# A change to a kernel

A Trainium2 kernel in raw Bass. Each change is traced through the code before it is run; then its result is given, and at the end why.

## The inputs

From the reference program:

~~~python
kernel_name = 'mk_conv_preact_d2_conv_nhwc64_85dc10'
_drawn_inputs = setup_inputs
def setup_inputs(seed: int = 0):
    np.random.seed(seed)
    _w = jnp.asarray
    def _rec_inputs():
        import jax
        import jax.numpy as jnp
        _gk = jax.random.key(seed)
        x = -0.000125 + 0.9999 * jax.random.normal(jax.random.fold_in(_gk, 1), (8, 256, 256, 64), jnp.float32)
        return x
    x = _rec_inputs()
    def _L0_conv_setup():
        import jax, jax.numpy as jnp
        import numpy as np
        MODES = 16
        DIMS = 2
        WIDTH = 64
        key = jax.random.key(seed)
        k1, k2, k3, k4 = jax.random.split(key, 4)
        scale = 1.0 / (np.sqrt(2.0) * WIDTH * WIDTH)
        bound = np.sqrt(1.0 / WIDTH)
        x = jax.random.normal(k1, (8, 256, 256, WIDTH), dtype=jnp.float32)
        conv = scale * jax.random.normal(k2, (2, MODES, MODES, WIDTH, WIDTH), dtype=jnp.float32)
        skip_kernel = jax.random.uniform(k3, (WIDTH, WIDTH), minval=-bound, maxval=bound, dtype=jnp.float32)
        skip_bias = jax.random.uniform(k4, (WIDTH,), minval=-bound, maxval=bound, dtype=jnp.float32)
        return {'x': x, 'conv': conv, 'skip_kernel': skip_kernel, 'skip_bias': skip_bias}
    _L0_conv_all = _L0_conv_setup()
    _L0_conv_in = {k: v for k, v in _L0_conv_all.items() if k in ('conv', 'skip_kernel', 'skip_bias', )}
    del _L0_conv_all
    def _L1_conv_setup():
        import jax, jax.numpy as jnp
        import numpy as np
        def _complex_matmul_2d(a, w):
            wr, wi = (w[..., 0], w[..., 1])
            ar, ai = (jnp.real(a), jnp.imag(a))
            out_r = jnp.einsum('bixy,ioxy->boxy', ar, wr) - jnp.einsum('bixy,ioxy->boxy', ai, wi)
            out_i = jnp.einsum('bixy,ioxy->boxy', ai, wr) + jnp.einsum('bixy,ioxy->boxy', ar, wi)
            return out_r + 1j * out_i
        key = jax.random.key(seed)
        ks = jax.random.split(key, 5)
        B, M, N, C, NM = (16, 256, 256, 64, 32)
        x = jax.random.normal(ks[0], (B, M, N, C), dtype=jnp.float32)
        fw_scale = 1.0 / (C * C) ** 0.5 * 0.5
        fw1 = jax.random.normal(ks[1], (C, C, NM, NM, 2), dtype=jnp.float32) * fw_scale
        fw2 = jax.random.normal(ks[2], (C, C, NM, NM, 2), dtype=jnp.float32) * fw_scale
        W = jax.random.normal(ks[3], (C, C), dtype=jnp.float32) * (1.0 / C ** 0.5)
        b = jnp.zeros((C,), dtype=jnp.float32)
        return {'x': x, 'fw1': fw1, 'fw2': fw2, 'W': W, 'b': b}
    _L1_conv_all = _L1_conv_setup()
    _L1_conv_in = {k: v for k, v in _L1_conv_all.items() if k in ('fw1', 'fw2', 'W', 'b', )}
    del _L1_conv_all
    return {
        "x": x,
        "L0_conv_conv": _L0_conv_in["conv"],
        "L0_conv_skip_kernel": _L0_conv_in["skip_kernel"],
        "L0_conv_skip_bias": _L0_conv_in["skip_bias"],
        "L1_conv_fw1": _L1_conv_in["fw1"],
        "L1_conv_fw2": _L1_conv_in["fw2"],
        "L1_conv_W": _L1_conv_in["W"],
        "L1_conv_b": _L1_conv_in["b"],
    }
def setup_inputs(seed=0):
    import zlib
    import numpy as np
    out = dict(_drawn_inputs(seed))
    spreads = {'L1_conv_b': (0.0, 0.1)}
    factors = {'L0_conv_conv': 200.0, 'L1_conv_fw1': 200.0, 'L1_conv_fw2': 200.0, 'L1_conv_W': 200.0}
    for name, (base, spread) in spreads.items():
        noise = np.random.default_rng([zlib.crc32(name.encode()), seed]).standard_normal(out[name].shape)
        drawn = base * np.exp(spread * noise) if base else spread * noise
        out[name] = jnp.asarray(drawn.astype(out[name].dtype))
    for name, factor in factors.items():
        out[name] = (out[name] * factor).astype(out[name].dtype)
    return out
~~~

## The kernel

This version passes the check below. Parts that the changes do not touch are left out, as marked.

~~~python
from contextlib import ExitStack
import numpy as np
import concourse.bass as bass
from concourse import mybir
F32 = mybir.dt.float32
F16 = mybir.dt.float16
ALU = mybir.AluOpType
ACT = mybir.ActivationFunctionType
AX = mybir.AxisListType
N = 256
C = 64
P = 128
HALVES = N // P
K0 = 16
# ... lines 15 to 25 stand in the diff
        self.nc, self.stack = nc, ExitStack()
    def sb(self, name, shape, dt=F32):
        return self.stack.enter_context(self.nc.sbuf_tensor(name, shape, dt))
    def ps(self, name, shape, dt=F32):
        return self.stack.enter_context(self.nc.psum_tensor(name, shape, dt))
    def sem(self, name):
        return self.stack.enter_context(self.nc.semaphore(name))
    def __enter__(self):
        return self
    def __exit__(self, *e):
        return self.stack.__exit__(*e)
def load_constants(nc, pairs):
    with Memory(nc) as m:
        landed = m.sem("constants_landed")
        with nc.Block() as block:
            @block.sync
            def _(sp):
# ... lines 43 to 245 stand in the diff
    return fw.rearrange("i o x y r -> i o (x y r)")[:, :, bass.ds(at, KC * 2 * K1)]
def norm_0(nc, B, gram, apply, modes_x, planes_d, x1_modes, fw, fw_first, w):
    MODES = K0 * K0
    MC = 64
    MB = 32
    XB = 8
    xm = x1_modes
    with Memory(nc) as m:
        products = m.sb("products", [P, B, C])
        scratch = m.sb("scratch", [P, B, C])
        sums = m.sb("sums", [P, 2, B])
        means = m.sb("means", [P, 2, B])
        var = m.sb("var", [P, B])
# ... lines 259 to 312 left out
        block = m.stack.enter_context(nc.Block())
# ... lines 314 to 324 left out
        def _(sp):
            for b in range(B):
                sp.dma_start(xm[0:C, b, :, :, :], modes_x[b]).then_inc(modes_landed, 16)
                sp.dma_start(xm[C:, b, 0:K0, :, :], modes_x[b, :, 0:K0]).then_inc(modes_landed, 16)
# ... lines 329 to 353 left out
        def _(pool):
            nc.gpsimd.memset(zeros[:, :], 0.0).then_inc(zeroed, 1)
            pool.wait_ge(zeroed, 1)
            for d, other in ((slice(0, C), slice(C, P)), (slice(C, P), slice(0, C))):
                nc.gpsimd.memset(apply[d, :, :, other], 0.0).then_inc(zeroed, 1)
            pool.wait_ge(zeroed, 3)
            for part in range(2):
                for g in range(2):
                    pool.dma_start(planes_d[:, part, g, K0:K1, COS_0:ROWS, :].rearrange("b y k c -> b y (k c)"),
                                   zeros[:, :]).then_inc(zeros_stored, 16)
            for t in range(6):
                pool.wait_ge(plane_taken, 2 * (t + 1))
                high, low = plane_slots(t)
                nc.gpsimd.tensor_tensor(low, planes[t % 2][:, :, :], high, ALU.subtract).then_inc(plane_split, 1)
            pool.wait_ge(zeros_stored, 16 * 4)
        @block.scalar
        def _(act):
            for n in range(2):
                act.wait_ge(var_ready, n + 1)
                nc.scalar.activation(std[0:P >> n, :], var[0:P >> n, :], ACT.Sqrt).then_inc(std_ready, 1)
                if n == 1:
                    act.wait_ge(centered, 1)
                    for b in range(1, B, 2):
                        v = xm[0:C, b, :, :, :].rearrange("p x r y -> p (x r y)")
                        nc.scalar.activation(v, v, ACT.Copy, scale=rstd[0:C, b:b + 1]).then_inc(x1_ready[1], 1)
                    break
                def high(t):
                    nc.scalar.activation(xm_parts[t % 2][:, 0, :], piece(t), ACT.Copy, scale=1 / 16).then_inc(xm_high, 1)
# ... lines 382 to 384 left out
                for t in range(PIECES):
                    act.wait_ge(U_ready, t + 1)
                    nc.scalar.activation(piece(t), ps_apply[t % 2][0:C, :], ACT.Copy).then_inc(U_taken, 1)
                    if t + 2 < PIECES:
                        high(t + 2)
                for t in range(6):
# ... lines 391 to 393 left out
                    for dst in (plane_slots(t)[0], planes[t % 2][:, :, :]):
                        nc.scalar.activation(dst, ps_plane[t % 2][0:B * K0, :, :], ACT.Copy).then_inc(plane_taken, 1)
        @block.vector
        def _(dve):
            count = [0]
            def step(ins):
                count[0] += 1
                ins.then_inc(chain, 1)
                dve.wait_ge(chain, count[0])
            def norm(n, rows):
# ... lines 404 to 407 left out
                nc.vector.tensor_scalar(var[0:rows, :], var[0:rows, :], 0.0, EPS, ALU.max, ALU.add).then_inc(var_ready, 1)
# ... lines 409 to 414 left out
                nc.vector.scalar_tensor_tensor(out=shift[0:rows, :], in0=means[0:rows, 0, :], scalar=-1.0,
                                               in1=rstd[0:rows, :], op0=ALU.mult, op1=ALU.mult).then_inc(shift_ready, 1)
# ... lines 417 to 425 left out
            nc.vector.tensor_scalar(sums[:, 0, :], xm[:, :, 0, 0, 0], 1 / N, None, ALU.mult).then_inc(sums_ready, 1)
# ... lines 427 to 431 left out
            for b in range(B):
                for d in range(2):
                    rows = slice(d * C, (d + 1) * C)
# ... lines 435 to 442 left out
            for d in range(2):
                rows = slice(d * C, (d + 1) * C)
# ... lines 445 to 447 left out
            dve.sem_inc(input_ready, 1)
# ... lines 449 to 452 left out
            for d in halves:
                nc.vector.scalar_tensor_tensor(out=apply[d, :, 1, d], in0=A[d, :, :], scalar=16.0,
                                               in1=apply[d, :, 0, d], op0=ALU.mult,
                                               op1=ALU.subtract).then_inc(apply_ready, 1)
            dve.wait_ge(GA_ready, 1)
            nc.vector.tensor_tensor(scratch[0:C, :, :].rearrange("p b c -> p (b c)"), ps_products[0:C, 0:B * C],
                                    A[0:C, :, :].rearrange("p b c -> p (b c)"), ALU.mult).then_inc(AGA_ready, 1)
            for t in range(BANKS):
                for n in pieces_of(t):
                    dve.wait_ge(xm_high, n + 1)
                    v = xm_parts[n % 2]
                    nc.vector.scalar_tensor_tensor(out=v[:, 1, :], in0=piece(n), scalar=1 / 16, in1=v[:, 0, :],
                                                   op0=ALU.mult, op1=ALU.subtract).then_inc(xm_split, 1)
                dve.wait_ge(mix_ready, t + 1)
                v = ps_mix[t % 2][0:C, 0:MB * 2 * B].rearrange("p (k r b) -> p k r b", r=2, b=B)
                for r in range(2):
                    for x0 in range(MB // K0):
                        modes = v[:, x0 * K0:(x0 + 1) * K0, r, :].rearrange("p k b -> p b k")
# ... lines 471 to 475 left out
            dve.sem_inc(S_ready, 1)
# ... lines 477 to 499 left out
            nc.vector.tensor_scalar(sums[0:C, 0, :], xm[0:C, :, 0, 0, 0], 1 / N, None, ALU.mult).then_inc(sums_ready, 1)
# ... lines 501 to 509 left out
        def _(pe):
# ... lines 511 to 559 left out
            for t in range(6):
# ... lines 561 to 563 left out
                r, eye = ((0, "eye"), (1, "eye"), (0, "minus_eye"))[plane]
# ... lines 565 to 572 left out
def mixing_1(nc, B, x1_modes, fw, fw_first, mixed):
    SL = 2
    MG = K1 // 4
    R = 2 * 2 * B
    with Memory(nc) as m:
# ... lines 578 to 581 left out
        ps = [[m.ps(f"mix_ps{i}{h}", [P, MG // 2, 2 * C]) for h in range(2)] for i in range(2)]
        landed = [m.sem(f"fw_landed{i}") for i in range(SL)]
# ... lines 584 to 590 left out
        block = m.stack.enter_context(nc.Block())
        TURN = 8
# ... lines 593 to 595 left out
        def _(sp):
            def load(t, i):
                at = sp.snap((t * (TURN // KC) + i) * (KC * 2 * K1))
                sp.wait_ge(ready, t * TURN + (i + 1) * KC)
                for f in range(2):
                    sp.dma_start(fw_slot(weights[i % SL], f), fw_chunk(fw[f], at)).then_inc(landed[i % SL], 16)
            sp.sem_inc(landed[0], 32)
            with sp.Fori(0, K1 // TURN - 1) as t:
                for i in range(TURN // KC):
                    load(t, i + 1)
            for i in range(TURN // KC - 1):
                at = (K1 - TURN + (i + 1) * KC) * 2 * K1
                sp.wait_ge(ready, K1 - TURN + (i + 2) * KC)
                for f in range(2):
                    slot = (i + 1) % SL
                    sp.dma_start(fw_slot(weights[slot], f), fw_chunk(fw[f], at)).then_inc(landed[slot], 16)
# ... lines 612 to 678 left out
        def _(dve):
            dve.sem_inc(taken_high, 2)
            with dve.Fori(0, K1 // TURN) as t:
                for i in range(TURN):
                    x = t * TURN + i
                    dve.wait_ge(ready, x + 1 + AHEAD)
                    dve.wait_ge(stored[i % 2], t * (128 * TURN // 2) + 128 * (i // 2) + 1)
                    for rows in quadrants():
                        last = nc.vector.tensor_copy(out[i % 2][rows, MG // 2:, :], ps[i % 2][1][rows, :, :])
                    last.then_inc(taken_high, 1)
PROJECT_SCALE = 1.0 / (N * float(np.sqrt(np.float32(N * (N // 2 + 1)))))
def project_1(nc, B, mixed, planes_d, w):
    Q = K1 // 4 + 1
    STEP = 3
    STEPS = 2 * Q // STEP
    LOADS = 4
    STORES = 11
    with Memory(nc) as m:
# ... lines 697 to 699 left out
        turned = [m.sb(f"turned{i}", [P, STEP, P]) for i in range(2)]
# ... lines 701 to 704 left out
        landed = [m.sem(f"raw_landed{i}") for i in range(2)]
        combined = m.sem("combined")
        summed = m.sem("summed")
        turn_ready = m.sem("turn_ready")
        turn_taken = m.sem("turn_taken")
# ... lines 710 to 713 left out
        block = m.stack.enter_context(nc.Block())
# ... lines 715 to 752 left out
        def _(dve):
# ... lines 754 to 777 left out
            for b in range(B):
                for s in range(STEPS):
                    n = b * STEPS + s
                    dve.wait_ge(out_high, n + 1)
                    high, low = out_slots(b, s)
                    for g in range(2):
                        last = nc.vector.scalar_tensor_tensor(out=low[:, g], in0=ps_out[n % 4][:, :, g, :],
# ... lines 785 to 792 left out
        def _(pe):
            def turn(n):
                b, s = divmod(n, STEPS)
                if s == 0:
                    pe.wait_ge(summed, 2 * (b + 1))
                if n >= 2:
                    pe.wait_ge(turn_taken, n - 1)
                for j in range(STEP):
                    h, q = divmod(s * STEP + j, Q)
                    last = nc.tensor.transpose(ps_turn[n % 2][:, j, :],
                                               GH[b % 2][:, q, h, :, :].rearrange("p r c -> p (r c)"), w["eye"][:, :])
                last.then_inc(turn_ready, 1)
            turn(0)
            for n in range(B * STEPS):
# ... lines 807 to 811 left out
                for j in range(STEP):
                    h = (n % STEPS * STEP + j) // Q
                    first = n % STEPS == 0 and j == 0
# ... lines 815 to 817 left out
                        nc.tensor.matmul(ps_out[n % 4][:, 0, 0, :], w["eye"][0:1, :], w["bias_n"][0:1, :],
                                         start=False, stop=True)
                last.then_inc(out_ready, 1)
        @block.scalar
        def _(act):
            def take_turn(n):
                act.wait_ge(turn_ready, n + 1)
                if n >= 2:
                    act.wait_ge(out_ready, n - 1)
                nc.scalar.activation(turned[n % 2][:, :, :], ps_turn[n % 2][:, :, :], ACT.Copy).then_inc(turn_taken, 1)
            take_turn(0)
            for n in range(B * STEPS):
                b, s = divmod(n, STEPS)
                if n + 1 < B * STEPS:
                    take_turn(n + 1)
                if b >= 2 and s == 0:
                    act.wait_ge(stored[b % 2], 16 * STORES * (b // 2))
                act.wait_ge(out_ready, n + 1)
                nc.scalar.activation(out_slots(b, s)[0], ps_out[n % 4][:, :, :, :].rearrange("p j g c -> p g j c"),
                                     ACT.Copy, scale=PROJECT_SCALE).then_inc(out_high, 1)
# ... lines 838 to 844 left out
WB = 128
# ... lines 846 to 848 left out
UW = 8
# ... lines 850 to 857 left out
def pass_2(nc, B, x, y, apply, planes, w):
    with Memory(nc) as m:
# ... lines 860 to 864 left out
        turned = [m.sb(f"x_turned{i}", [P, 2, UW // 2, P], F16) for i in range(2)]
# ... lines 866 to 877 left out
        turn_ready = m.sem("x_turn_ready")
# ... lines 879 to 885 left out
        block = m.stack.enter_context(nc.Block())
# ... lines 887 to 894 left out
        def _(sp):
            def load(b, ch):
                wq, hh = chunk_at(ch)
                sp.wait_ge(turn_ready, (b * CHUNKS + ch + 1) * UNITS)
# ... lines 899 to 905 left out
            def fill_tiles(b, t):
                sp.wait_ge(col_taken, group_number(b, t, GROUPS_2 - 1) + 3)
                high, low, zero = high_tile[t], low_tile[t], tile_0[t]
# ... lines 909 to 911 left out
            def image(b, last):
                for ch in range(CHUNKS):
                    wq, hh = chunk_at(ch)
# ... lines 915 to 928 left out
            for i in range(Y_SLOTS):
                sp.sem_inc(y_stored[i], 1)
# ... lines 931 to 942 left out
        def _(act):
            def columns(b, t, g):
                act.wait_ge(col_ready, group_number(b, t, g) + 1)
                nc.scalar.activation(columns_of(high_tile[t], g), ps_col[g % 2][:, :, :], ACT.Copy,
                                     scale=1 / 16).then_inc(col_high, 1)
            def split(b, u):
                act.wait_ge(turn_ready, b * U + u + 1 + X_SLOTS * UNITS)
                act.wait_ge(y_ready, b * U + u + 1)
                nc.scalar.activation(turned[u % 2][:, 0, :, :], ps_turn[u % 2][:, :, :], ACT.Copy).then_inc(turn_high, 1)
            def image(b, last):
                for u in range(U):
# ... lines 954 to 959 left out
                    nc.scalar.activation(relu[u % 2][:, :, :], ps_wave[u % 2][:, :, :], ACT.Relu,
                                         scale=1 / 16).then_inc(relu_ready, 1)
                    if group_of(u):
                        ahead, t, g = group_of(u)
# ... lines 964 to 967 left out
            act.sem_inc(relu_ready, 2)
# ... lines 969 to 975 left out
        def _(dve):
            dve.sem_inc(col_taken, 2)
            dve.sem_inc(turn_split, 2)
            dve.sem_inc(y_done, 2)
            def columns(b, t, g):
                dve.wait_ge(col_high, group_number(b, t, g) + 1)
                nc.vector.scalar_tensor_tensor(out=columns_of(low_tile[t], g)[0:ROWS], in0=ps_col[g % 2][0:ROWS, :, :],
                                               scalar=1 / 16, in1=columns_of(high_tile[t], g)[0:ROWS],
                                               op0=ALU.mult, op1=ALU.subtract).then_inc(col_taken, 1)
            def split(b, u):
                dve.wait_ge(turn_high, b * U + u + 1)
                v = turned[u % 2]
                nc.vector.tensor_tensor(v[:, 1, :, :], ps_turn[u % 2][:, :, :], v[:, 0, :, :],
                                        ALU.subtract).then_inc(turn_split, 1)
            def image(b, last):
                for u in range(U):
# ... lines 992 to 996 left out
                    if group_of(u):
                        ahead, t, g = group_of(u)
# ... lines 999 to 1006 left out
                    nc.vector.scalar_tensor_tensor(out=y_out[ch % Y_SLOTS][:, j * UW:(j + 1) * UW, :]
# ... lines 1008 to 1010 left out
                                                   op0=ALU.mult, op1=ALU.add).then_inc(y_done, 1)
# ... lines 1012 to 1018 left out
        def _(pe):
            pe.sem_inc(turn_ready, X_SLOTS * UNITS)
            pe.sem_inc(y_ready, 2)
            def turn(b, u):
                ch, j = divmod(u, UNITS)
                if j == 0:
                    pe.wait_ge(x_landed[ch % X_SLOTS], 16 * (b * (CHUNKS // X_SLOTS) + ch // X_SLOTS + 1))
                pe.wait_ge(turn_split, b * U + u + 1)
                for k in range(UW // 2):
                    at = j * UW + 2 * k
                    last = nc.tensor.transpose(ps_turn[u % 2][:, k, :], x_in[ch % X_SLOTS][:, at:at + 2, :]
                                               .rearrange("p w c -> p (w c)"), w["eye"][:, :])
                last.then_inc(turn_ready, 1)
            def columns(b, t, g):
                pe.wait_ge(col_taken, group_number(b, t, g) + 1)
                if (t, g) == (0, 0):
                    pe.wait_ge(planes_landed, 32 * (b + 1))
                for c in range(GC):
                    for q in range(2):
                        last = nc.tensor.matmul(ps_col[g % 2][:, c, :], D[:, :, g * GC + c],
                                                w["waves_w"][:, q, t * WB:(t + 1) * WB], start=(q == 0), stop=(q == 1))
                last.then_inc(col_ready, 1)
            def image(b, last):
                for u in range(U):
                    ch, j = divmod(u, UNITS)
                    wq, hh = chunk_at(ch)
                    t = u // UB
                    w0 = wq * W2 + j * UW - t * WB
                    high, low, zero = (v[t][:, w0:w0 + UW, :] for v in (high_tile, low_tile, tile_0))
# ... lines 1048 to 1060 left out
                    if group_of(u):
                        ahead, tt, g = group_of(u)
# ... lines 1063 to 1067 left out
                    for k in range(UW // 2):
                        for n, (p, q) in enumerate(((0, 0), (0, 1), (1, 0))):
                            mm = nc.tensor.matmul(
                                ps_y[u % 2][:, 2 * k:2 * k + 2, :].rearrange("p w c -> p (w c)"), turned[u % 2][:, p, k, :],
                                apply[:, bass.ds(b, 1), q, :].rearrange("p o c -> p (o c)"),
                                start=False, stop=(n == 2 and k == UW // 2 - 1))
                    mm.then_inc(y_ready, 1)
            for g in range(GROUPS_2):
                columns(0, 0, g)
            turn(0, 0)
            with pe.Fori(0, B - 1) as b:
                image(b, False)
            image(B - 1, True)
def dft_constants():
    def parts(a):
        hi = a.astype(np.float16)
        return np.stack([hi, (a - hi).astype(np.float16)], -2)
    def angle(n, k):
        return 2 * np.pi * ((n[:, None] * k[None, :]) % N) / N
    t = {}
    n = np.arange(N)
    a = angle(n, np.arange(K1))
    cos, sin = np.cos(a), np.sin(a)
# ... lines 1091 to 1099 stand in the diff
    t["waves_w"] = parts(np.concatenate([e, e], 0))
    k = np.arange(K1 + 1)
    a = angle(k, n).reshape(K1 + 1, HALVES, P)
    rows = parts(np.concatenate([np.cos(a), -np.sin(a[1:])], 0))
    high, low = rows[:, :, 0], rows[:, :, 1]
    e = np.zeros((P, HALVES, 2, P), np.float16)
    e[COS_1:ROWS_1] = high[:, :, None]
    e[AGAIN:, :, 0], e[AGAIN:, :, 1] = low[COS_1 + 1:SIN_1], low[SIN_1:]
    t["waves_h1"] = e
    high, low = (np.concatenate([v[:K0], v[SIN_1:SIN_1 + K0 - 1]], 0) for v in (high, low))
    t["waves_h0"] = np.concatenate([high, high, low[1:]], 0)
    eye = np.eye(P, dtype=np.float32)
    t["eye"] = eye
    t["minus_eye"] = -eye[:C, :C]
    t["eye_twice"] = np.concatenate([eye[:C, :C]] * 2, 0)
    t["ones"] = np.ones((P, 1), np.float32)
    c = np.arange(P)
    t["sum_parts"] = ((c[:, None] % C == c[None, :] % C) * np.where(c < C, 1, 2)[:, None]).astype(np.float32)
    t["pair_mean"] = (((c[:, None] // 2) == (c[None, :] % C) // 2) * 0.5).astype(np.float32)
    return t
def prepare(nc, w):
    with Memory(nc) as m:
        done = m.sem("prepared")
        block = m.stack.enter_context(nc.Block())
        @block.vector
        def _(dve):
            project, re, im = w["project"], slice(0, C), slice(C, 2 * C)
            nc.vector.memset(project[:, :, :], 0.0).then_inc(done, 1)
            nc.vector.tensor_scalar(w["bias_n"][:, :], w["bias"][:, :], N / PROJECT_SCALE, None, ALU.mult).then_inc(done, 1)
            dve.wait_ge(done, 2)
            for h, rows, cols in ((0, re, re), (0, im, im), (1, im, re)):
                nc.vector.tensor_tensor(project[rows, h, cols], w["W"][rows, :], w["eye"][rows, rows],
                                        ALU.add).then_inc(done, 1)
            dve.wait_ge(done, 5)
            nc.vector.tensor_scalar(project[re, 1, im], project[re, 0, re], -1.0, None, ALU.mult).then_inc(done, 1)
def two_fourier_layers(nc, x, conv, skip_kernel, skip_bias, fw1, fw2, W, bias, y, tables):
    B = x.shape[0]
    scratch = {}
    for name, shape, dt in (("modes_x", (B, C, K1, 2, K1), F32), ("planes", (B, 2, 2, K1, ROWS, C), F16),
                            ("mixed", (2, B, 2, K1 // 8 + 1, K1, 8, 2 * C), F32)):
        scratch[name] = nc.dram_tensor(name, shape, dt, kind="Internal").ap()
    with Memory(nc) as m:
        w = {name: m.sb(f"c_{name}", list(t.shape), t.dtype) for name, t in tables.items()}
        loads = [(w[name][:], tables[name]) for name in tables]
        for name, shape in (("skip", [P, C]), ("W", [P, C]), ("project", [P, 2, 2 * C]), ("skip_bias", [C, 1]),
                            ("bias", [1, C]), ("bias_n", [1, C])):
            w[name] = m.sb(f"w_{name}", shape)
        for d in range(2):
            loads.append((w["skip"][d * C:(d + 1) * C, :], skip_kernel))
            loads.append((w["W"][d * C:(d + 1) * C, :], W))
        loads.append((w["skip_bias"][:, :], skip_bias.unsqueeze(1)))
        loads.append((w["bias"][:, :], bias.unsqueeze(0)))
        w["conv"] = conv
# ... lines 1153 to 1159 stand in the diff
            fw_first = mm.sb("fw_first", [P, C, KC, 2 * K1])
            norm_0(nc, B, gram, apply, scratch["modes_x"], scratch["planes"], x1_modes, (fw1, fw2), fw_first, w)
            mixing_1(nc, B, x1_modes, (fw1, fw2), fw_first, scratch["mixed"])
        project_1(nc, B, scratch["mixed"], scratch["planes"], w)
        pass_2(nc, B, x, y, apply, scratch["planes"], w)
def kernel(x, L0_conv_conv, L0_conv_skip_kernel, L0_conv_skip_bias, L1_conv_fw1, L1_conv_fw2, L1_conv_W, L1_conv_b):
    import concourse.bacc as bacc
    from concourse.bass_utils import run_bass_kernel_spmd
    nc = bacc.Bacc("TRN2", target_bir_lowering=False, num_devices=1)
    given = {"x": x, "conv": L0_conv_conv, "skip_kernel": L0_conv_skip_kernel, "skip_bias": L0_conv_skip_bias,
             "fw1": L1_conv_fw1, "fw2": L1_conv_fw2, "W": L1_conv_W, "b": L1_conv_b}
    arrays = {}
    def take(name, a, kind="ExternalInput"):
        a = np.ascontiguousarray(a)
        arrays[name] = a
        return nc.dram_tensor(name, a.shape, mybir.dt.from_np(a.dtype), kind=kind).ap()
    args = [take(f"in_{name}", a) for name, a in given.items()]
    tables = {name: take(f"table_{name}", a) for name, a in dft_constants().items()}
    y = nc.dram_tensor("out_y", np.shape(x), F32, kind="ExternalOutput").ap()
    two_fourier_layers(nc, *args, y, tables)
    return run_bass_kernel_spmd(nc, [arrays], core_ids=[0]).results[0]["out_y"]
~~~

## The check

Each version is built for the chip and then run in the instruction-level simulator with its race detector on. The run must end, and the outputs must be finite and agree with the reference within bounds. A version can fail by a data race, a semaphore race, a deadlock, NaN or inf, wrong values, a read of memory that it has not written, or a refusal by the build. The simulator fills memory that was never written with NaN and refuses most reads of bytes that still belong to an earlier tile.

## Change 1, to the kernel above

~~~diff
--- before.py
+++ after.py
@@ -15,11 +15,9 @@
 K1 = 32
 EPS = 1e-5
 CW = 16
-SLOTS = 8
-CPH = HALVES * P // CW
-CG = 8
-GROUPS = C // CG
-ROW_BANKS = 4
+QUADS = 4
+ROW_W = 8
+TURN_C = 4
 KC = 2
 class Memory:
     def __init__(self, nc):
@@ -43,203 +41,255 @@
                 for dst, src in pairs:
                     sp.dma_start(dst, src).then_inc(landed, 16)
                 sp.wait_ge(landed, 16 * len(pairs))
-def pass_1(nc, B, x, modes_x, gram, rows_dft, cols_dft):
+def pass_1(nc, B, x, modes_x, gram, rows_dft, cols_dft, eye):
     with Memory(nc) as m:
-        stage = [m.sb(f"stage{s}", [P, CW, C]) for s in range(SLOTS)]
-        parts = [m.sb(f"parts{i}", [P, HALVES, P, 2 * C], F16) for i in range(2)]
-        rows = m.sb("rows", [P, HALVES, 2, 2, K1, C], F16)
+        stage = [[m.sb(f"stage{s}_{i}", [P, CW, C]) for i in range(QUADS)] for s in range(2)]
+        parts = [m.sb(f"parts{s}", [P, QUADS, CW, 2 * C], F16) for s in range(2)]
+        rows = [m.sb(f"rows{i}", [P, C, P]) for i in range(2)]
+        turned = m.sb("rows_turned", [P, P, C])
         modes = m.sb("modes", [P, K1 // 2, 2 * K1])
-        row_ps = [m.ps(f"row_ps{i}", [P, CG, 2 * K1]) for i in range(ROW_BANKS)]
+        row_ps = [m.ps(f"row_ps{i}", [P, ROW_W, C]) for i in range(2)]
         gram_ps = m.ps("gram_ps", [P, 512])
+        turn_ps = [m.ps(f"turn_ps{i}", [P, TURN_C, P]) for i in range(2)]
         mode_ps = [m.ps(f"mode_ps{i}", [P, K1 // 4, 2 * K1]) for i in range(2)]
-        landed = [m.sem(f"chunk_landed{s}") for s in range(SLOTS)]
-        high_act = m.sem("high_act")
-        high_dve = m.sem("high_dve")
-        low = [m.sem("low_dve"), m.sem("low_pool")]
-        half_used = m.sem("half_used")
+        landed = [[m.sem(f"stage_landed{s}_{i}") for i in range(QUADS)] for s in range(2)]
+        high = m.sem("parts_high")
+        low = m.sem("parts_low")
+        parts_used = m.sem("parts_used")
         gram_ready = m.sem("gram_ready")
         gram_taken = m.sem("gram_taken")
         rows_ready = m.sem("rows_ready")
-        rows_high = m.sem("rows_high")
-        rows_taken = m.sem("rows_taken")
+        rows_taken = [m.sem("rows_taken_act"), m.sem("rows_taken_dve")]
+        turn_ready = m.sem("turn_ready")
+        turn_taken = [m.sem("turn_taken_act"), m.sem("turn_taken_dve")]
         modes_ready = m.sem("modes_ready")
         modes_taken = m.sem("modes_taken")
         modes_stored = m.sem("modes_stored")
         block = m.stack.enter_context(nc.Block())
-        IC = 2 * CPH
-        SPLITS_BESIDE = (3, 3, 3, 3, 2, 2, 0, 0)
-        CPG = CPH // GROUPS
-        LAG = 2 * CPG
-        def low_count(b, c):
-            return b * (IC // 2) + c // 2 + 1
+        STEPS = P // CW
+        HALF_STEPS = 2 * STEPS
+        TURN_STEPS = C // (2 * TURN_C)
+        KP = K1 // 2
+        KP_STEP = KP // (HALF_STEPS - TURN_STEPS)
+        def images(eng, image):
+            image(0, 0, False, False)
+            with eng.Fori(0, (B - 2) // 2) as n:
+                image(2 * n + 1, 1, True, False)
+                image(2 * n + 2, 0, True, False)
+            image(B - 1, 1, True, True)
         @block.sync
         def _(sp):
             with sp.Fori(0, B) as b:
-                for c in range(IC):
-                    wh, k = divmod(c, CPH)
-                    hh, w0 = divmod(k * CW, P)
-                    sp.wait_ge(low[c % 2], low_count(b, c))
-                    sp.dma_start(
-                        stage[c % SLOTS][:, :, :],
-                        x[bass.ds(b, 1), hh * P:(hh + 1) * P, wh * P + w0:wh * P + w0 + CW, :]
-                        .rearrange("o h w c -> h (o w) c"),
-                    ).then_inc(landed[c % SLOTS], 16)
-        def chunk_parts(c):
-            wh, k = divmod(c, CPH)
-            hh, w0 = divmod(k * CW, P)
-            t = parts[wh][:, hh, w0:w0 + CW, :]
-            return t[:, :, 0:C], t[:, :, C:2 * C]
-        def beside(b, wh, g, last, multiply=False):
-            if multiply:
-                first, count = g * CPG - LAG, CPG
-            else:
-                first, count = sum(SPLITS_BESIDE[:g]), SPLITS_BESIDE[g]
-            for c in range((wh + 1) * CPH + first, (wh + 1) * CPH + first + count):
-                if c < IC:
-                    yield b, c
-                elif not last:
-                    yield b + 1, c - IC
-        def row_slot(wh, g):
-            return [rows[:, wh, p, :, :, g * CG:(g + 1) * CG].rearrange("w r k c -> w c (r k)")
-                    for p in range(2)]
-        def wait_for_chunk(eng, b, c):
-            eng.wait_ge(landed[c % SLOTS], 16 * (b * (IC // SLOTS) + c // SLOTS + 1))
-            if c % CPH < 2:
-                eng.wait_ge(half_used, 2 * b + c // CPH + 1)
+                for t in range(STEPS):
+                    for i in range(QUADS):
+                        hh, blk = divmod(i, 2)
+                        sp.wait_ge(low, (b * STEPS + t) * QUADS + i + 1)
+                        sp.dma_start(
+                            stage[t % 2][i][:, :, :],
+                            x[bass.ds(b, 1), hh * P:(hh + 1) * P, blk * P + t * CW:blk * P + (t + 1) * CW, :]
+                            .rearrange("o h w c -> h (o w) c")).then_inc(landed[t % 2][i], 16)
+        def next_step(b, t):
+            return (b, t + 1) if t + 1 < STEPS else (b + 1, 0)
         @block.scalar
         def _(act):
-            def split(b, c):
-                if c % 4:
-                    wait_for_chunk(act, b, c)
-                    nc.scalar.activation(chunk_parts(c)[0], stage[c % SLOTS][:, :, :], ACT.Copy).then_inc(high_act, 1)
-            def image(b, last):
-                for wh in range(HALVES):
-                    for g in range(GROUPS):
-                        act.wait_ge(rows_ready, (b * HALVES + wh) * GROUPS + g + 1)
-                        nc.scalar.activation(row_slot(wh, g)[0], row_ps[g % ROW_BANKS][:, :, :],
-                                             ACT.Copy, scale=1 / 16).then_inc(rows_high, 1)
-                        for at in beside(b, wh, g, last):
-                            split(*at)
-                act.wait_ge(modes_ready, 2 * b + 1)
+            def split(b, t, i):
+                act.wait_ge(landed[t % 2][i], 16 * (b * (STEPS // 2) + t // 2 + 1))
+                if i == 0:
+                    act.wait_ge(parts_used, b * STEPS + t + 1)
+                nc.scalar.activation(parts[t % 2][:, i, :, 0:C], stage[t % 2][i][:, :, :], ACT.Copy).then_inc(high, 1)
+            def take_rows(b, parity, t):
+                act.wait_ge(rows_ready, 2 * (b * STEPS + t) + 1)
+                if t == 0:
+                    act.wait_ge(turn_ready, b * 2 * TURN_STEPS)
+                j = t * CW
+                nc.scalar.activation(rows[parity][:, :, j:j + ROW_W], row_ps[0][:, :, :].rearrange("p w c -> p c w"),
+                                     ACT.Copy).then_inc(rows_taken[0], 1)
+            def take_turn(b, s):
+                act.wait_ge(turn_ready, (b * TURN_STEPS + s) * 2 + 1)
+                if s == 0:
+                    act.wait_ge(modes_ready, 2 * b + 1)
+                c = s * 2 * TURN_C
+                nc.scalar.activation(turned[:, :, c:c + TURN_C], turn_ps[0][:, :, :].rearrange("p c n -> p n c"),
+                                     ACT.Copy).then_inc(turn_taken[0], 1)
+            def take_modes(b):
+                act.wait_ge(modes_ready, 2 * b + 2)
                 act.wait_ge(modes_stored, 32 * b + 1)
                 nc.scalar.activation(modes[:, 0:K1 // 4, :], mode_ps[0][:, :, :], ACT.Copy,
-                                     scale=1 / 16).then_inc(modes_taken, 1)
+                                     scale=1 / 256).then_inc(modes_taken, 1)
+            def store_modes(b, last):
                 act.wait_ge(modes_taken, 2 * b + 4)
                 for q in range(2):
                     dst = modes_x[b:b + 1] if last else modes_x[bass.ds(b, 1), :, :, :, :]
                     act.dma_start(dst.rearrange("o c (k q) r y -> q c (o k) (r y)", q=2)[q],
                                   modes[q * C:(q + 1) * C, :, :]).then_inc(modes_stored, 16)
+            def image(b, parity, lag, last):
+                for t in range(STEPS):
+                    ahead = not (last and t + 1 == STEPS)
+                    nb, nt = next_step(b, t)
+                    if ahead:
+                        split(nb, nt, 0)
+                    take_rows(b, parity, t)
+                    if lag and 2 * t < TURN_STEPS:
+                        take_turn(b - 1, 2 * t)
+                    if ahead:
+                        split(nb, nt, 1)
+                        split(nb, nt, 2)
+                    if lag and 2 * t + 1 < TURN_STEPS:
+                        take_turn(b - 1, 2 * t + 1)
+                    if ahead:
+                        split(nb, nt, 3)
+                    if lag and t == 6:
+                        take_modes(b - 1)
+                if lag:
+                    store_modes(b - 1, False)
             act.sem_inc(modes_stored, 1)
-            for c in range(CPH):
-                split(0, c)
-            with act.Fori(0, B - 1) as b:
-                image(b, False)
-            image(B - 1, True)
+            for i in range(QUADS):
+                split(0, 0, i)
+            images(act, image)
+            for s in range(TURN_STEPS):
+                take_turn(B - 1, s)
+            take_modes(B - 1)
+            store_modes(B - 1, True)
             act.wait_ge(modes_stored, 32 * B + 1)
-        def wait_for_high(eng, b, c):
-            if c % 4 == 0:
-                eng.wait_ge(high_dve, b * (IC // 4) + c // 4 + 1)
-            else:
-                eng.wait_ge(high_act, b * (IC * 3 // 4) + c - c // 4)
-        @block.gpsimd
-        def _(pool):
-            pool.sem_inc(low[1], SLOTS // 2)
-            with pool.Fori(0, B) as b:
-                for c in range(1, IC, 2):
-                    wait_for_high(pool, b, c)
-                    hi, lo = chunk_parts(c)
-                    nc.gpsimd.tensor_tensor(lo, stage[c % SLOTS][:, :, :], hi, ALU.subtract).then_inc(low[1], 1)
         @block.vector
         def _(dve):
-            dve.sem_inc(low[0], SLOTS // 2)
+            dve.sem_inc(low, 2 * QUADS)
             dve.sem_inc(gram_taken, 1)
-            dve.sem_inc(rows_taken, ROW_BANKS)
             dve.sem_inc(modes_taken, 2)
-            def split(b, c):
-                hi, lo = chunk_parts(c)
-                if c % 4 == 0:
-                    wait_for_chunk(dve, b, c)
-                    nc.vector.tensor_copy(hi, stage[c % SLOTS][:, :, :]).then_inc(high_dve, 1)
-                if c % 2 == 0:
-                    wait_for_high(dve, b, c)
-                    nc.vector.tensor_tensor(lo, stage[c % SLOTS][:, :, :], hi, ALU.subtract).then_inc(low[0], 1)
-            def image(b, last):
-                for wh in range(HALVES):
-                    for g in range(GROUPS):
-                        dve.wait_ge(rows_high, (b * HALVES + wh) * GROUPS + g + 1)
-                        hi, lo = row_slot(wh, g)
-                        nc.vector.scalar_tensor_tensor(out=lo, in0=row_ps[g % ROW_BANKS][:, :, :], scalar=1 / 16,
-                                                       in1=hi, op0=ALU.mult, op1=ALU.subtract).then_inc(rows_taken, 1)
-                        if wh == 1 and g == LAG // CPG:
-                            dve.wait_ge(gram_ready, b + 1)
-                            nc.vector.tensor_copy(gram[:, bass.ds(b, 1), :].rearrange("p o c -> p (o c)"),
-                                                  gram_ps[:, 0:C]).then_inc(gram_taken, 1)
-                        for at in beside(b, wh, g, last):
-                            split(*at)
-                dve.wait_ge(modes_ready, 2 * b + 2)
+            for i in range(2):
+                dve.sem_inc(rows_taken[i], 1)
+                dve.sem_inc(turn_taken[i], 1)
+            dve.sem_inc(parts_used, 2)
+            dve.sem_inc(modes_ready, 1)
+            def split(b, t, i):
+                dve.wait_ge(high, (b * STEPS + t) * QUADS + i + 1)
+                v = parts[t % 2]
+                nc.vector.tensor_tensor(v[:, i, :, C:2 * C], stage[t % 2][i][:, :, :], v[:, i, :, 0:C],
+                                        ALU.subtract).then_inc(low, 1)
+            def take_rows(b, parity, t):
+                dve.wait_ge(rows_ready, 2 * (b * STEPS + t) + 2)
+                if t == 0:
+                    dve.wait_ge(turn_ready, b * 2 * TURN_STEPS)
+                j = t * CW + ROW_W
+                nc.vector.tensor_copy(rows[parity][:, :, j:j + ROW_W],
+                                      row_ps[1][:, :, :].rearrange("p w c -> p c w")).then_inc(rows_taken[1], 1)
+            def take_turn(b, s):
+                dve.wait_ge(turn_ready, (b * TURN_STEPS + s) * 2 + 2)
+                if s == 0:
+                    dve.wait_ge(modes_ready, 2 * b + 1)
+                c = s * 2 * TURN_C + TURN_C
+                nc.vector.tensor_copy(turned[:, :, c:c + TURN_C],
+                                      turn_ps[1][:, :, :].rearrange("p c n -> p n c")).then_inc(turn_taken[1], 1)
+            def take_gram(b):
+                dve.wait_ge(gram_ready, b + 1)
+                nc.vector.tensor_copy(gram[:, bass.ds(b, 1), :].rearrange("p o c -> p (o c)"),
+                                      gram_ps[:, 0:C]).then_inc(gram_taken, 1)
+            def take_modes(b):
+                dve.wait_ge(modes_ready, 2 * b + 3)
                 dve.wait_ge(modes_stored, 32 * b + 1)
-                nc.vector.tensor_scalar(modes[:, K1 // 4:, :], mode_ps[1][:, :, :], 1 / 16, None,
+                nc.vector.tensor_scalar(modes[:, K1 // 4:, :], mode_ps[1][:, :, :], 1 / 256, None,
                                         ALU.mult).then_inc(modes_taken, 1)
-            for c in range(CPH):
-                split(0, c)
-            with dve.Fori(0, B - 1) as b:
-                image(b, False)
-            image(B - 1, True)
+            def image(b, parity, lag, last):
+                for t in range(STEPS):
+                    ahead = not (last and t + 1 == STEPS)
+                    nb, nt = next_step(b, t)
+                    if lag and t == 0:
+                        take_gram(b - 1)
+                    if ahead:
+                        split(nb, nt, 0)
+                    if lag and 2 * t < TURN_STEPS:
+                        take_turn(b - 1, 2 * t)
+                    if ahead:
+                        split(nb, nt, 1)
+                        split(nb, nt, 2)
+                    take_rows(b, parity, t)
+                    if lag and 2 * t + 1 < TURN_STEPS:
+                        take_turn(b - 1, 2 * t + 1)
+                    if ahead:
+                        split(nb, nt, 3)
+                if lag:
+                    take_modes(b - 1)
+            for i in range(QUADS):
+                split(0, 0, i)
+            images(dve, image)
+            take_gram(B - 1)
+            for s in range(TURN_STEPS):
+                take_turn(B - 1, s)
+            take_modes(B - 1)
         @block.tensor
         def _(pe):
-            def products(b, c):
-                wh, k = divmod(c, CPH)
-                hh, w0 = divmod(k * CW, P)
-                if c == 0:
+            def row_products(b, t, half):
+                if half == 0:
+                    pe.wait_ge(low, (b * STEPS + t + 1) * QUADS + 2 * QUADS)
+                pe.wait_ge(rows_taken[half], b * STEPS + t + 1)
+                v = parts[t % 2]
+                n = 0
+                for hh in range(HALVES):
+                    for p, q in ((0, 0), (0, 1), (1, 0)):
+                        for blk in range(2):
+                            last = nc.tensor.matmul(
+                                row_ps[half][blk * C:(blk + 1) * C, :, :], rows_dft[:, hh, q, :],
+                                v[:, 2 * hh + blk, half * ROW_W:(half + 1) * ROW_W, p * C:(p + 1) * C],
+                                start=(n == 0), stop=(n == 5))
+                        n += 1
+                last.then_inc(rows_ready, 1)
+            def gram_products(b, t, half):
+                if t == 0 and half == 0:
                     pe.wait_ge(gram_taken, b + 1)
-                pe.wait_ge(low[c % 2], low_count(b, c) + SLOTS // 2)
-                for w in range(w0, w0 + CW):
-                    col = parts[wh][:, hh, w, :]
-                    last = nc.tensor.matmul(gram_ps[:, 0:C], col, col[:, 0:C], start=(c == 0 and w == w0),
-                                            stop=(c == IC - 1 and w == w0 + CW - 1))
-                if c == IC - 1:
-                    last.then_inc(gram_ready, 1)
-            def image(b, last_image):
-                for wh in range(HALVES):
+                for i in range(QUADS):
+                    for w in range(half * ROW_W, (half + 1) * ROW_W):
+                        col = parts[t % 2][:, i, w, :]
+                        first = (t, half, i, w) == (0, 0, 0, 0)
+                        final = (t, half, i, w) == (STEPS - 1, 1, QUADS - 1, CW - 1)
+                        last = nc.tensor.matmul(gram_ps[:, 0:C], col, col[:, 0:C], start=first, stop=final)
+                if half == 1:
+                    last.then_inc(parts_used, 1)
+                    if t == STEPS - 1:
+                        pe.wait_ge(parts_used, (b + 1) * STEPS + 2)
+                        pe.sem_inc(gram_ready, 1)
+            def turn(b, parity, s):
+                if s == 0:
                     for i in range(2):
-                        pe.wait_ge(low[i], low_count(b, (wh + 1) * CPH - 1) + SLOTS // 2)
-                    for g in range(GROUPS):
-                        pe.wait_ge(rows_taken, (b * HALVES + wh) * GROUPS + g + 1)
-                        for c in range(CG):
-                            n = 0
-                            for hh in range(HALVES):
-                                for p, q in ((0, 0), (0, 1), (1, 0)):
-                                    last = nc.tensor.matmul(
-                                        row_ps[g % ROW_BANKS][:, c, :], parts[wh][:, hh, :, p * C + g * CG + c],
-                                        rows_dft[:, hh, q, :], start=(n == 0), stop=(n == 5))
-                                    n += 1
-                        last.then_inc(rows_ready, 1)
-                        if g == GROUPS - 1 and wh == 0:
-                            pe.sem_inc(half_used, 1)
-                        for at in beside(b, wh, g, last_image, multiply=True):
-                            products(*at)
-                    if wh == 1:
-                        pe.sem_inc(half_used, 1)
-                pe.wait_ge(rows_taken, (b + 1) * HALVES * GROUPS + ROW_BANKS)
+                        pe.wait_ge(rows_taken[i], (b + 1) * STEPS + 1)
                 for i in range(2):
-                    pe.wait_ge(modes_taken, 2 * b + i + 1)
-                    for j in range(K1 // 4):
-                        kx = 2 * (i * K1 // 4 + j)
-                        n = 0
-                        for wh in range(HALVES):
-                            for ri in range(2):
-                                for p, q in ((0, 0), (0, 1), (1, 0)):
-                                    last = nc.tensor.matmul(
-                                        mode_ps[i][:, j, :], rows[:, wh, p, ri, kx:kx + 2, :],
-                                        cols_dft[:, wh, q, ri, :], start=(n == 0), stop=(n == 11))
-                                    n += 1
-                    last.then_inc(modes_ready, 1)
-            pe.sem_inc(half_used, 2)
-            for c in range(CPH - LAG):
-                products(0, c)
-            with pe.Fori(0, B - 1) as b:
-                image(b, False)
-            image(B - 1, True)
+                    pe.wait_ge(turn_taken[i], b * TURN_STEPS + s + 1)
+                    for c in range(TURN_C):
+                        last = nc.tensor.transpose(turn_ps[i][:, c, :],
+                                                   rows[parity][:, (2 * s + i) * TURN_C + c, :], eye[:, :])
+                    last.then_inc(turn_ready, 1)
+            def columns(b, s):
+                if s == 0:
+                    for i in range(2):
+                        pe.wait_ge(turn_taken[i], (b + 1) * TURN_STEPS + 1)
+                for kp in range(s * KP_STEP, (s + 1) * KP_STEP):
+                    i, j = divmod(kp, KP // 2)
+                    if j == 0:
+                        pe.wait_ge(modes_taken, 2 * b + i + 1)
+                    n = 0
+                    for blk in range(2):
+                        for ri in range(2):
+                            at = blk * C + ri * K1 + 2 * kp
+                            last = nc.tensor.matmul(mode_ps[i][:, j, :],
+                                                    turned[:, at:at + 2, :].rearrange("p k c -> p (k c)"),
+                                                    cols_dft[:, blk, ri, :], start=(n == 0), stop=(n == 3))
+                            n += 1
+                    if j == KP // 2 - 1:
+                        last.then_inc(modes_ready, 1)
+            def image(b, parity, lag, last):
+                for t in range(STEPS):
+                    for half in range(2):
+                        row_products(b, t, half)
+                        gram_products(b, t, half)
+                        s = 2 * t + half
+                        if lag and s < TURN_STEPS:
+                            turn(b - 1, 1 - parity, s)
+                        elif lag:
+                            columns(b - 1, s - TURN_STEPS)
+            images(pe, image)
+            for s in range(TURN_STEPS):
+                turn(B - 1, 1, s)
+            for s in range(HALF_STEPS - TURN_STEPS):
+                columns(B - 1, s)
 def fw_slot(weights, f):
     return weights[f * C:(f + 1) * C, :, :, :].rearrange("i o x y -> i o (x y)")
 def fw_chunk(fw, at):
@@ -1091,9 +1141,7 @@
     e = np.concatenate([cos, -sin], 1)
     t["rows_dft"] = parts(e.reshape(HALVES, P, 2 * K1).transpose(1, 0, 2))
     e = np.stack([np.concatenate([cos, -sin], 1), np.concatenate([sin, cos], 1)], 1)
-    e = e.reshape(HALVES, P, 2, 2 * K1).transpose(1, 0, 2, 3)
-    hi = e.astype(np.float16)
-    t["cols_dft"] = np.stack([hi, (e - hi).astype(np.float16)], 2)
+    t["cols_dft"] = e.reshape(HALVES, P, 2, 2 * K1).transpose(1, 0, 2, 3).astype(np.float32)
     a = angle(np.arange(K1), n)
     weight = np.where(np.arange(K1) > 0, 2.0, 1.0)[:, None]
     e = np.concatenate([weight * np.cos(a), -weight * np.sin(a)], 0)
@@ -1153,7 +1201,7 @@
         load_constants(nc, loads)
         prepare(nc, w)
         gram = m.sb("gram", [P, B, C])
-        pass_1(nc, B, x, scratch["modes_x"], gram, w["rows_dft"], w["cols_dft"])
+        pass_1(nc, B, x, scratch["modes_x"], gram, w["rows_dft"], w["cols_dft"], w["eye"])
         apply = m.sb("apply", [P, B, 2, P], F16)
         with Memory(nc) as mm:
             x1_modes = mm.sb("x1_modes", [P, B, K1, 2, K1])
~~~

### Trace

**Step 1. The hunks in order.**
- Constants: `SLOTS`, `CPH`, `CG`, `GROUPS` and `ROW_BANKS` go; `QUADS = 4`, `ROW_W = 8` and `TURN_C = 4` come in.
- `pass_1` buffers: `stage[2][4]`, `parts[2]`, fp32 `rows[2]`, `turned` and `modes` in SBUF. PSUM has `row_ps` ×2, `gram_ps`, `turn_ps` ×2 and `mode_ps` ×2. Among the semaphores, `high`, `parts_used`, `turn_ready` and `turn_taken` are new.
- Sync: loads run by step `t` and quad `i`.
- Scalar: `split`, `take_rows`, `take_turn`, `take_modes`, `store_modes`.
- The gpsimd block is removed.
- Vector: low parts, the second half of the row, turn and mode evacuations, and the gram evacuation.
- Tensor: row products with the DFT stationary, gram, fp32 transposes, fp32 column products.
- `cols_dft` becomes fp32 `[128, 2, 2, 64]`. The caller passes `w["eye"]`.

**Step 2. Space.** Stage takes 8 × 4096 B = 32 KiB, parts 2 × 16384 B = 32 KiB, rows 2 × 32768 B = 64 KiB, turned 32 KiB and modes 4 KiB, 164 KiB in all. The removed set was 32 + 128 + 32 + 4 = 196 KiB, so SBUF use shrinks. In PSUM, `row_ps` is 8·64·4 = 2048 B, `turn_ps` 4·128·4 = 2048 B and `mode_ps` 8·64·4 = 2048 B. With gram that makes seven of eight banks.

**Step 3. Constants derived.** `STEPS` = 128/16 = 8, `HALF_STEPS` = 16, `TURN_STEPS` = 64/8 = 8, `KP` = 16 and `KP_STEP` = 16/8 = 2. `images` runs image 0, then a Fori of 3 trips for images 1 to 6, then image 7. Parities are 0,1,0,1,…,1.

**Step 4. Row products.** Do the two interleaved groups in one bank clear each other? `row_ps[half][blk * C:(blk + 1) * C, :, :]` puts blk 0 on quadrants 0–1 and blk 1 on quadrants 2–3. The Trainium skill's PSUM page confines a first matmul's clear to the bank and the quadrants written, so the groups are independent. `n` advances after both blks, giving one start and one stop per group. Each output is 512 fp32 columns, one bank.

**Step 5. Values.** Rows hold partition (blk, ri, k), then c, then w, at `j = t * CW` or `t * CW + ROW_W`. A transpose gives w on partitions. `at = blk * C + ri * K1 + 2 * kp` then selects two k by 64 c. `cols_dft[:, blk, ri, :]` matches the (half, re/im) order. Scaling was 1/16 twice and is now 1/256 once. The numbers agree.

**Step 6. Loads and splits.** With `dve.sem_inc(low, 2 * QUADS)`, `low` stands at 8 + 4g + i + 1 after split (g, i). The load for step g waits for 4g + i + 1, which is split (g−2, i), the same slot. That split waited on `high`, so both stage readers are done. `landed` rises 16 per load, four loads per image per slot, matching `16 * (b * (STEPS // 2) + t // 2 + 1)`. No overwrite is possible here.

**Step 7. Parts reuse.** `parts_used` starts at 2 and rises once per step on the last gram matmul. Scalar waits for g + 1, meaning step g−2 is complete. Earlier row matmuls are covered because matmuls complete in program order. The removed gpsimd work had its waits on `high` and its `low` count; both now sit in the vector `split`.

**Step 8. Image 0.** There `lag` is False, so no transposes run. `row_products(0, t, half)` waits for `rows_taken[half] >= t + 1`. The initial 1 plus one per take satisfies this. `take_rows(0, 0, 0)` waits for `turn_ready >= 0`. Image 0 runs through and leaves `turn_ready` at 0, since only `turn` increments it and no engine gives it an initial increment.

**Step 9. Is the `t == 0` wait in `take_rows` right for image 1?** The line is `act.wait_ge(turn_ready, b * 2 * TURN_STEPS)`, which for b = 1 asks for 16. Each `turn(b, parity, s)` adds 2, so 16 means all eight turns of image 0. What must be finished before `rows[1]` is written is image b−2, a count of 16·(b−1), because `rows` has two buffers. The wait asks for one image more.

**Step 10. Can those 16 arrive?** Turns of image 0 are issued inside image 1: `turn(b - 1, 1 - parity, s)` with `s = 2 * t + half`, over t = 0 to 3. Running PE in image 1:
- t = 0, half 0: row products, gram, then `turn(0, 0, 0)`. Its wait `turn_taken[i] >= 1` is met by the initial increments. `turn_ready` becomes 2.
- t = 0, half 1: row products, gram, then `turn(0, 0, 1)`. It needs `turn_taken[0] >= 2`, the increment of scalar's `take_turn(0, 0)`.

Scalar in image 1, t = 0 runs `split(1, 1, 0)`, then `take_rows(1, 1, 0)`, and only afterwards `take_turn(0, 0)`. It stops in `take_rows` at `turn_ready >= 16` while the count is 2.

**Step 11. Does another path release it?** Vector does run `take_turn(0, 0)` ahead of its own `take_rows`, but that raises only `turn_taken[1]`. `turn_taken[0]` is incremented after the start by scalar alone. Even past that point, PE at t = 1 would need `rows_taken[0] >= 1*8 + 1 + 1 = 10`, which scalar's blocked `take_rows(1, 1, 0)` supplies. So scalar waits on PE and PE waits on scalar. Vector also stops: it meets the same 16 in its `take_rows`, if not an earlier wait. The ring holds on every schedule.

**Step 12. Remaining places.** `modes_ready` starts at 1; the waits 2b+1, 2b+2 and 2b+3 fit columns of the previous image, half 0 and half 1. `modes_taken` at 2b+4 before the store covers both evacuations. `gram_ready` is raised only after PE waits for its own `parts_used` count. These close, though the image-1 block prevents most from being reached.

**Step 13. Weighing.** Nothing in image 0 shows an unordered access, an unwritten read or an illegal operand. The certain fault is the `turn_ready` threshold, one image too high for a double-buffered `rows`. The forecast is that the run stops in image 1, step 0, with scalar at `turn_ready >= 16` and PE at `turn_taken[0] >= 2`.

Verdict before the run: it deadlocks (chance of passing: 3 in 100).

### Result

The version deadlocked.

~~~text
DeadlockException: Deadlock detected!
simulate(): machine quiescent with 23 timeline(s) still parked — deadlock:
  core 0 I-1253: parked on SemWait { wait: SyncWait { sync_type: semaphore, id: 110, ant_name: Some("parts_high"), wait_mode: sem_ge_reg, wait_value: None, wait_reg: Some("DVE_tmp_1250") }, receive_overhead_ns: 7 }
  core 0 I-15180: parked on SemWait { wait: SyncWait { sync_type: semaphore, id: 111, ant_name: Some("parts_low"), wait_mode: sem_ge_reg, wait_value: None, wait_reg: Some("SP_tmp_233") }, receive_overhead_ns: 0 }
  core 0 I-2755: parked on SemWait { wait: SyncWait { sync_type: semaphore, id: 119, ant_name: Some("turn_taken_act"), wait_mode: sem_ge_reg, wait_value: None, wait_reg: Some("PE_tmp_2752") }, receive_overhead_ns: 29 }
[cut]
~~~

## Trying a fix

Steps 9 to 11 found this fault. In the message PE is parked on `turn_taken_act`, the ring's tensor side. The vector wait on `parts_high` and sync's on `parts_low` follow from scalar's missing `split(1, 1, 1)`. Scalar's own line is in the cut part.

~~~diff
--- before.py
+++ after.py
@@ -100,6 +100,4 @@
             def take_rows(b, parity, t):
                 act.wait_ge(rows_ready, 2 * (b * STEPS + t) + 1)
-                if t == 0:
-                    act.wait_ge(turn_ready, b * 2 * TURN_STEPS)
                 j = t * CW
                 nc.scalar.activation(rows[parity][:, :, j:j + ROW_W], row_ps[0][:, :, :].rearrange("p w c -> p c w"),
@@ -129,4 +127,6 @@
                     if ahead:
                         split(nb, nt, 0)
+                    if lag and t == 0:
+                        act.wait_ge(turn_ready, (b - 1) * 2 * TURN_STEPS)
                     take_rows(b, parity, t)
                     if lag and 2 * t < TURN_STEPS:
@@ -169,6 +169,4 @@
             def take_rows(b, parity, t):
                 dve.wait_ge(rows_ready, 2 * (b * STEPS + t) + 2)
-                if t == 0:
-                    dve.wait_ge(turn_ready, b * 2 * TURN_STEPS)
                 j = t * CW + ROW_W
                 nc.vector.tensor_copy(rows[parity][:, :, j:j + ROW_W],
@@ -196,4 +194,5 @@
                     if lag and t == 0:
                         take_gram(b - 1)
+                        dve.wait_ge(turn_ready, (b - 1) * 2 * TURN_STEPS)
                     if ahead:
                         split(nb, nt, 0)
~~~

Image b now waits for 16·(b−1), all turns of image b−2, which PE issued during image b−1; that is the last use of `rows[parity]`. Image 1 asks for 0, and image 0 skips the wait, so no negative count arises. Space and increments stay as they were. The remaining risk is a fault in the lagged turns, columns or stores, which never ran in full; their counts close when recounted. Chance of passing: 88 in 100.

The patched version passed the check.

The run confirms the cause: with both thresholds lowered, every image completes and the check passes; the version was not run on a chip. The patch cures the fault and keeps the change and its overlap. The new waits add no order: for images 2 and up, each engine's `take_modes(b - 2)` in image b−1 already waits for columns issued behind all those turns, and image 1 waits for 0. Dropping them is another repair, untested.

## Why change 1 failed

The rule is in the code: a wait must not need, directly or through other engines' waits, an increment that is issued behind it on its own engine. Before the change the column products had no one-image lag: PE issued an image's column products ahead of the next image's row products, so `rows_ready` from that one in-order queue already covered the reuse of `rows`. A chip would hang too (not run); the Trainium skill's page on debugging hangs names unsatisfiable semaphore waits as a cause.

The trace in hindsight. Steps 9 to 11 decided it, and they hold. Recounts agree: 164 KiB, seven banks, and waits for 2 on `turn_taken[0]` and for 10 on `rows_taken[0]`. Step 11 left vector's park open with "if not an earlier wait"; the message settles it as `parts_high`. Step 12 did not test `pe.wait_ge(modes_taken, 2 * b + i + 1)`, which for half 0 can be met with one engine's increment still to come. PE's `turn_taken` waits at the start of `columns` order it: each engine's `take_turn` for an image follows its `take_modes` of the image before. The patched version reached these lines and the checker raised nothing.

To carry over. When a stage is moved to lag one image behind a double-buffered producer, recount every reuse wait: with two buffers the last use of the image two back must be ordered before the write, by this wait or by another, and the increments that a wait needs must not depend on work queued behind it on the waiting engine.
